# A change to a kernel

A Trainium2 kernel in Tile for eight cores. Each change is traced through the code before it is run; then its result is given, and at the end why.

## The inputs

From the reference program:

~~~python
kernel_name = 'mk_xattn_ffn_d1_seqx_r4_17b2b6'
~~~

The reference program's inputs, by name, type and shape, before any split over the cores:

~~~text
x: bfloat16 [1, 2048, 256]
ctx_1024: bfloat16 [1, 1601, 256]
L0_xattn_w1: bfloat16 [256, 1024]
L0_xattn_b1: bfloat16 [1024]
L0_xattn_w2: bfloat16 [1024, 256]
L0_xattn_b2: bfloat16 [256]
L0_xattn_g1: bfloat16 [256]
L0_xattn_beta1: bfloat16 [256]
L0_xattn_g2: bfloat16 [256]
L0_xattn_beta2: bfloat16 [256]
L0_xattn_g3: bfloat16 [256]
L0_xattn_beta3: bfloat16 [256]
L0_ffn_wg: bfloat16 [8, 256]
L0_ffn_w1: bfloat16 [8, 512, 256]
L0_ffn_w3: bfloat16 [8, 512, 256]
L0_ffn_w2: bfloat16 [8, 256, 512]
~~~

## The kernel

This version passes the check below.

~~~python
import numpy as np
import ml_dtypes
import concourse.bass as bass
import concourse.tile as tile
from concourse import mybir
BF = mybir.dt.bfloat16
F32 = mybir.dt.float32
ACTF = mybir.ActivationFunctionType
ALU = mybir.AluOpType
AX = mybir.AxisListType
EPS = 1e-5
NEG = -30000.0
def input_shard_spec():
    return {}
def kernel(tc: tile.TileContext, ins: dict, outs: list) -> None:
    nc = tc.nc
    out = outs[0]
    x = ins["x"][0, :, :]
    ctx = ins["ctx_1024"][0, :, :]
    P = 128
    D = 256
    NC = 13
    pq_ = np.arange(128)[:, None] - np.arange(128)[None, :]
    incl = np.where(pq_ <= 0, 0.0, NEG)
    excl = np.where(pq_ < 0, 0.0, NEG)
    mask_d = nc.inline_tensor(np.concatenate([incl] * 8 + [excl] * 7, axis=1).astype(ml_dtypes.bfloat16), name="causal")
    identf_d = nc.inline_tensor(np.eye(128).astype(np.float32), name="identity32")
    ident_d = nc.inline_tensor(np.eye(128).astype(ml_dtypes.bfloat16), name="identity")
    pid_s = nc.sync.partition_id()
    from contextlib import ExitStack
    es = ExitStack()
    with es:
        const = es.enter_context(tc.tile_pool(name="const", bufs=1))
        work = es.enter_context(tc.tile_pool(name="work", bufs=3))
        small = es.enter_context(tc.tile_pool(name="small", bufs=6))
        psS = es.enter_context(tc.tile_pool(name="psS", bufs=5, space=bass.MemoryType.PSUM))
        psO = es.enter_context(tc.tile_pool(name="psO", bufs=2, space=bass.MemoryType.PSUM))
        psT = es.enter_context(tc.tile_pool(name="psT", bufs=1, space=bass.MemoryType.PSUM))
        nc.scalar.preload_act_table_set("natural_log_exp_and_others")
        xq = const.tile([P, 2, D], BF, name="xq")
        nc.sync.dma_start(
            out=xq[:],
            in_=x.rearrange("(t p c) d -> p t c d", c=8, p=P)[:, :, bass.ds(pid_s, 1), :].rearrange("p t c d -> p t (c d)"),
        )
        ident = const.tile([P, P], BF, name="ident")
        nc.scalar.dma_start(out=ident[:], in_=ident_d[:, :])
        ct = const.tile([P, 2, 1664], BF, name="ct")
        nc.sync.dma_start_transpose(out=ct[:, :, 0:800], in_=ctx[0:800, :])
        nc.sync.dma_start_transpose(out=ct[:, :, 800:1600], in_=ctx[800:1600, :])
        mask = const.tile([P, 8 * P], BF, name="mask")
        nc.sync.dma_start(out=mask[:], in_=mask_d[:, bass.ds((7 - pid_s) * P, 8 * P)])
        vecs = const.tile([16, P], BF, name="vecs")
        for r, nme, n in ((0, "L0_xattn_g1", 2), (2, "L0_xattn_beta1", 2), (4, "L0_xattn_g2", 2), (6, "L0_xattn_beta2", 2), (8, "L0_xattn_b1", 8)):
            nc.scalar.dma_start(out=vecs[r:r + n, :], in_=ins[nme][:].rearrange("(r p) -> r p", p=P))
        wgn = const.tile([8, D], BF, name="wgn")
        nc.scalar.dma_start(out=wgn[:], in_=ins["L0_ffn_wg"][:, :])
        identf = const.tile([P, P], F32, name="identf")
        nc.scalar.dma_start(out=identf[:], in_=identf_d[:, :])
        ones = const.tile([P, 512], BF, name="ones")
        nc.vector.memset(ones[:], 1.0)
        epst = const.tile([P, 1], F32, name="epst")
        nc.vector.memset(epst[:], EPS)
        mhalf = const.tile([P, 1], F32, name="mhalf")
        nc.vector.memset(mhalf[:], -0.5)
        warm = psO.tile([P, 512], F32, name="o")
        for i in range(14):
            nc.tensor.matmul(warm[:], lhsT=ones[:, 0:P], rhs=ones[:], start=True, stop=True)
        msgv = const.tile([P, 2, D + 2], BF, name="msgv")
        nc.vector.memset(msgv[:, :, D:D + 2], 1.0)
        msgk = const.tile([P, 2, D], BF, name="msgk")
        yv = [const.tile([P, 8, D + 2], BF, name="yv%d" % t) for t in range(2)]
        yT = [const.tile([P, 8, D], BF, name="yT%d" % t) for t in range(2)]
        cv = const.tile([P, NC, D + 2], BF, name="cv")
        nc.vector.memset(cv[:, :, D:D + 1], 1.0)
        count = [0]
        class Unique:
            def tile(self, shape, dtype, name):
                count[0] += 1
                return const.tile(shape, dtype, name="%s_%d" % (name, count[0]))
        one = Unique()
        def stats(src, n):
            mv = one.tile([P, n, 2], F32, name="mv%d" % n)
            for j in range(n):
                st = one.tile([P, 6], F32, name="bst")
                nc.vector.bn_stats(out=st[:], in_=src(j))
                nc.vector.bn_aggr(out=mv[:, j, :], in_=st[:])
            rstd = one.tile([P, n, 1], F32, name="rstd%d" % n)
            nc.scalar.activation(rstd[:], mv[:, :, 1:2], ACTF.Ln, bias=epst[:])
            nc.scalar.activation(rstd[:], rstd[:], ACTF.Exp, scale=-0.5)
            return mv, rstd
        def normalize(dst, src, mv, rstd, j):
            nc.vector.tensor_scalar(out=dst, in0=src, scalar1=mv[:, j, 0:1], scalar2=rstd[:, j, :], op0=ALU.subtract, op1=ALU.mult)
        yf = const.tile([P, 2, D], F32, name="yf")
        dl = const.tile([P, 2, D], BF, name="dl")
        sd = const.tile([P, 2, 1], F32, name="sd")
        junk = const.tile([P, D], BF, name="junk")
        def query(t):
            mv, rs = stats(lambda j: xq[:, t, :], 1)
            normalize(msgv[:, t, 0:D], xq[:, t, :], mv, rs, 0)
            pq = psT.tile([P, 2, P], BF, name="pst")
            for k in range(2):
                nc.tensor.transpose(pq[:, k, :], msgv[:, t, k * P:(k + 1) * P], ident[:])
            nc.vector.tensor_copy(msgk[:, t, :], pq[:].rearrange("p k q -> p (k q)"))
            return mv, rs
        def query_low(t, mv, rs):
            normalize(yf[:, t, :], xq[:, t, :], mv, rs, 0)
            nc.vector.tensor_sub(dl[:, t, :], yf[:, t, :], msgv[:, t, 0:D])
            nc.scalar.activation(junk[:], msgv[:, t, 0:D], ACTF.Square, scale=0.25, accum_out=sd[:, t, :])
        mv0, rs0 = query(0)
        mv1, rs1 = query(1)
        with tc.collective(replica_groups=[list(range(8))], shared_outs=[b[t][:] for b in (yT, yv) for t in range(2)], sems=4) as cc:
            moves = [(yT[0], msgk, 0), (yT[1], msgk, 1), (yv[0], msgv, 0), (yv[1], msgv, 1)]
            for sem, (dst, src, t) in zip(cc.sems, moves):
                cc.remote_dma_broadcast_einops(dst[:], src[:, t, :], remote_sem=sem, repeat="R p f -> S p R f")
            for sem, (dst, src, t) in zip(cc.sems, moves):
                cc.wait_inc(sem, 16, acquire=[dst[:]])
        query_low(0, mv0, rs0)
        query_low(1, mv1, rs1)
        rows = {}
        for nme in ("L0_xattn_g1", "L0_xattn_beta1", "L0_xattn_g2", "L0_xattn_beta2", "L0_xattn_b2", "L0_xattn_g3", "L0_xattn_beta3"):
            tt = const.tile([P, D], BF, name="row_" + nme[9:])
            nc.sync.dma_start(out=tt[:], in_=ins[nme][:][None, :].to_broadcast([P, D]))
            rows[nme[9:]] = tt
        nc.sync.dma_start(out=cv[:, 0:12, 0:D], in_=ctx[0:1536, :].rearrange("(j p) d -> p j d", p=P))
        nc.sync.dma_start(out=cv[0:65, 12, 0:D], in_=ctx[1536:1601, :])
        wf1 = const.tile([P, 2, 1024], BF, name="wf1")
        nc.sync.dma_start(out=wf1[:], in_=ins["L0_xattn_w1"][:, :].rearrange("(k p) f -> p k f", p=P))
        wf2 = const.tile([P, 8, D], BF, name="wf2")
        nc.sync.dma_start(out=wf2[:], in_=ins["L0_xattn_w2"][:, :].rearrange("(k p) d -> p k d", p=P))
        w1t = const.tile([P, 8, 2, 512], BF, name="w1t")
        w3t = const.tile([P, 8, 2, 512], BF, name="w3t")
        w2t = const.tile([P, 8, 4, 256], BF, name="w2t")
        for e in range(8):
            nc.sync.dma_start_transpose(out=w1t[:, e, :, :], in_=ins["L0_ffn_w1"][e, :, :])
            nc.sync.dma_start_transpose(out=w3t[:, e, :, :], in_=ins["L0_ffn_w3"][e, :, :])
            nc.sync.dma_start_transpose(out=w2t[:, e, :, :], in_=ins["L0_ffn_w2"][e, :, :])
        ctail = const.tile([P, 2, 65], BF, name="ctail")
        def ctx_tail():
            pc = psT.tile([P, 2, 66], BF, name="pst")
            for k in range(2):
                nc.tensor.transpose(pc[:, k, 0:65], cv[0:65, 12, k * P:(k + 1) * P], ident[0:65, 0:65])
            nc.vector.tensor_copy(ctail[:], pc[:, :, 0:65])
        class Att:
            def __init__(self, qT, kT, vals, tiles, masked, own=None):
                self.qT, self.kT, self.vals, self.tiles, self.masked, self.own = qT, kT, vals, tiles, masked, own
                self.banks = [tiles[i:i + 4] for i in range(0, len(tiles), 4)]
                self.S = []
                self.run = None
            def scores(self):
                for bk in self.banks:
                    s = psS.tile([P, 4, P], F32, name="s")
                    self.S.append(s)
                    first = True
                    jj0 = self.masked(bk[0][0])
                    if jj0 is not None:
                        nc.tensor.matmul(s[:].rearrange("p a b -> p (a b)"), lhsT=ident[:], rhs=mask[:, 128 * jj0:128 * jj0 + 512], start=True, stop=False)
                        first = False
                    for i, (j, w) in enumerate(bk):
                        for k in range(2):
                            nc.tensor.matmul(s[0:w, i, :], lhsT=self.kT(j, k), rhs=self.qT(k), start=first, stop=(i == len(bk) - 1 and k == 1))
                            first = False
                    w0 = bk[0][1]
                    n = len(bk)
                    if w0 < P:
                        run = self.run
                        nc.vector.tensor_max(run[0:w0, :], s[0:w0, 0, :], run[0:w0, :])
                        continue
                    mx = one.tile([P, P], BF, name="mx")
                    nc.vector.tensor_reduce(out=mx[:], in_=s[:, 0:n, :].rearrange("p k q -> p q k"), axis=AX.X, op=ALU.max)
                    if self.run is None:
                        self.run = mx
                    else:
                        r2 = one.tile([P, P], BF, name="run")
                        nc.vector.tensor_max(r2[:], self.run[:], mx[:])
                        self.run = r2
            def maxes(self):
                pm = psT.tile([P, P], BF, name="pst")
                nc.tensor.transpose(pm[:], self.run[:], ident[:])
                nm = one.tile([P, 1], F32, name="nm")
                nc.vector.tensor_reduce(out=nm[:], in_=pm[:], axis=AX.X, op=ALU.max, negate=True)
                dg = one.tile([P, P], BF, name="dg")
                nc.vector.tensor_scalar_mul(dg[:], ident[:], nm[:])
                if self.own is not None:
                    pd = one.tile([P, 1], F32, name="pd")
                    nb = one.tile([P, 1], F32, name="nmb")
                    nc.vector.tensor_scalar_mul(nb[:], nm[:], 1.0 / 16.0)
                    nc.scalar.activation(pd[:], self.own[0], ACTF.Exp, bias=nb[:])
                    dp = one.tile([P, P], BF, name="dp")
                    nc.vector.tensor_scalar_mul(dp[:], ident[:], pd[:])
                self.p = []
                for b, bk in enumerate(self.banks):
                    w0 = bk[0][1]
                    n = len(bk)
                    s = self.S[b]
                    nc.tensor.matmul(s[0:w0, 0:n, :], lhsT=ones[:, 0:w0], rhs=dg[:, None, :].to_broadcast([P, n, P]), start=False, stop=True, skip_group_check=True)
                    p = one.tile([P, 4, P], BF, name="p")
                    nc.scalar.activation(p[0:w0, 0:n, :], s[0:w0, 0:n, :], ACTF.Exp, scale=1.0 / 16.0)
                    self.p.append(p)
                O = psO.tile([P, 512], F32, name="o")
                idx = 0
                last = len(self.tiles) - 1
                for b, bk in enumerate(self.banks):
                    for i, (j, w) in enumerate(bk):
                        nc.tensor.matmul(O[:, 0:D + 1], lhsT=self.p[b][0:w, i, :], rhs=self.vals(j)[0:w, 0:D + 1], start=(idx == 0), stop=(idx == last))
                        if idx == 0 and self.own is not None:
                            nc.tensor.matmul(O[:, 0:D], lhsT=dp[:], rhs=self.own[1], start=False, stop=False, skip_group_check=True)
                        idx += 1
                return O
        def residual(O, res):
            ri = one.tile([P, 1], F32, name="ri")
            nc.vector.reciprocal(ri[:], O[:, D:D + 1])
            r = one.tile([P, D], F32, name="r")
            nc.vector.scalar_tensor_tensor(out=r[:], in0=O[:, 0:D], scalar=ri[:], in1=res, op0=ALU.mult, op1=ALU.add)
            return r
        def lnorm(r, name, pool=True):
            if pool:
                st = one.tile([P, 6], F32, name="bst")
                nc.vector.bn_stats(out=st[:], in_=r[:])
                mv = one.tile([P, 1, 2], F32, name="mvp")
                nc.vector.bn_aggr(out=mv[:, 0, :], in_=st[:])
                ve = one.tile([P, 1], F32, name="ve")
                nc.vector.tensor_scalar_add(ve[:], mv[:, 0, 1:2], EPS)
                rs = one.tile([P, 1, 1], F32, name="rsp")
                nc.gpsimd.tensor_tensor(out=rs[:, 0, :], in0=ve[:], in1=mhalf[:], op=ALU.pow)
            else:
                mv, rs = stats(lambda j: r[:], 1)
            n = one.tile([P, D], F32, name=name)
            normalize(n[:], r[:], mv, rs, 0)
            return n
        def transposed(n, dst, scale, bias):
            pt = psT.tile([P, 2, P], F32, name="pst")
            for k in range(2):
                nc.tensor.transpose(pt[:, k, :], n[:, k * P:(k + 1) * P], identf[:])
            for k in range(2):
                if scale is None:
                    nc.vector.tensor_copy(dst[:, k, :], pt[:, k, :])
                else:
                    nc.vector.tensor_scalar(out=dst[:, k, :], in0=pt[:, k, :], scalar1=scale(k), scalar2=bias(k), op0=ALU.mult, op1=ALU.add)
        def self_att(t):
            tl = [(j, P) for j in range(8 * t + 8)]
            return Att(
                lambda k: msgk[:, t, k * P:(k + 1) * P],
                lambda j, k: yT[j // 8][:, j % 8, k * P:(k + 1) * P],
                lambda j: yv[j // 8][:, j % 8, :],
                tl, lambda j: j - 8 * t if j >= 8 * t else None, own=(sd[:, t, :], dl[:, t, :]))
        def ln1(t, O):
            r = residual(O, yf[:, t, :])
            n1 = lnorm(r, "n1")
            dst = one.tile([P, 2, P], BF, name="q2T")
            transposed(n1, dst, lambda k: cols[:, k:k + 1], lambda k: cols[:, 2 + k:3 + k])
            y1 = one.tile([P, D], F32, name="y1")
            nc.gpsimd.tensor_mul(y1[:], n1[:], rows["g1"][:])
            nc.gpsimd.tensor_add(y1[:], y1[:], rows["beta1"][:])
            return dst, y1
        y2T = const.tile([P, 2, 2, P], BF, name="y2T")
        ctl = [(j, P) for j in range(12)] + [(12, 65)]
        def cross_att(q2T):
            return Att(
                lambda k: q2T[:, k, :],
                lambda j, k: ct[:, k, j * P:(j + 1) * P] if j < 12 else ctail[:, k, :],
                lambda j: cv[:, j, :], ctl, lambda j: None)
        def ln2(t, O, y1):
            r = residual(O, y1[:])
            n2 = lnorm(r, "n2")
            transposed(n2, y2T[:, :, t, :], lambda k: cols[:, 4 + k:5 + k], lambda k: cols[:, 6 + k:7 + k])
            y2 = one.tile([P, D], F32, name="y2")
            nc.gpsimd.tensor_mul(y2[:], n2[:], rows["g2"][:])
            nc.gpsimd.tensor_add(y2[:], y2[:], rows["beta2"][:])
            nc.gpsimd.tensor_add(y2[:], y2[:], rows["b2"][:])
            return y2
        hT = const.tile([P, 2, 8, P], BF, name="hT")
        x1 = const.tile([P, 2, D], F32, name="x1")
        xb = const.tile([P, 2, D], F32, name="xb")
        xnTf = const.tile([P, 2, 2, P], F32, name="xnTf")
        xnT = const.tile([P, 2, 2, P], BF, name="xnT")
        we = const.tile([P, 2, 8], F32, name="we")
        def ffn(t, y2):
            for h in range(2):
                ph = psO.tile([P, 4, P], F32, name="o")
                for i in range(4):
                    f = 4 * h + i
                    for k in range(2):
                        nc.tensor.matmul(ph[:, i, :], lhsT=wf1[:, k, f * P:(f + 1) * P], rhs=y2T[:, k, t, :], start=(i == 0 and k == 0), stop=(i == 3 and k == 1))
                for i in range(4):
                    f = 4 * h + i
                    if i % 2 == 0:
                        nc.scalar.activation(hT[:, t, f, :], ph[:, i, :], ACTF.Relu, bias=cols[:, 8 + f:9 + f])
                    else:
                        nc.vector.tensor_scalar(out=hT[:, t, f, :], in0=ph[:, i, :], scalar1=cols[:, 8 + f:9 + f], scalar2=0.0, op0=ALU.add, op1=ALU.max)
            F = psO.tile([P, 512], F32, name="o")
            for f in range(8):
                nc.tensor.matmul(F[:, 0:D], lhsT=hT[:, t, f, :], rhs=wf2[:, f, :], start=(f == 0), stop=(f == 7))
            r = one.tile([P, D], F32, name="r")
            nc.vector.tensor_add(r[:], F[:, 0:D], y2[:])
            return r
        def ln34(t, r):
            nc.gpsimd.tensor_add(xb[:, t, :], xq[:, t, :], rows["beta3"][:])
            n3 = lnorm(r, "n3", True)
            t3 = one.tile([P, D], F32, name="t3")
            nc.vector.tensor_mul(t3[:], n3[:], rows["g3"][:])
            nc.vector.tensor_add(x1[:, t, :], t3[:], xb[:, t, :])
            n4 = lnorm(x1[:, t, :], "n4", True)
            pt = psT.tile([P, 2, P], F32, name="pst")
            for k in range(2):
                nc.tensor.transpose(pt[:, k, :], n4[:, k * P:(k + 1) * P], identf[:])
            nc.vector.tensor_copy(xnT[:, t, :, :], pt[:])
            nc.scalar.copy(xnTf[:, t, :, :], pt[:])
        mine = const.tile([P, 2, D], BF, name="mine")
        every = [const.tile([P, 8, D], BF, name="every%d" % t) for t in range(2)]
        ov = out[0, :, :].rearrange("(t p c) d -> p t c d", c=8, p=P)
        def router(t):
            pl = psT.tile([P, 8], F32, name="pst")
            for k in range(2):
                nc.tensor.matmul(pl[:], lhsT=xnTf[:, t, k, :], rhs=wgT[:, k, :], start=(k == 0), stop=(k == 1))
            lg = one.tile([P, 8], F32, name="lg")
            nc.vector.tensor_copy(lg[:], pl[:])
            mx8 = one.tile([P, 8], F32, name="mx8")
            nc.vector.max(mx8[:], lg[:])
            df = one.tile([P, 1], F32, name="df")
            nc.vector.tensor_sub(df[:], mx8[:, 0:1], mx8[:, 1:2])
            th = one.tile([P, 1], F32, name="th")
            nc.scalar.activation(th[:], df[:], ACTF.Tanh, scale=0.5)
            w2 = one.tile([P, 1], F32, name="w2")
            nc.vector.tensor_scalar(out=w2[:], in0=th[:], scalar1=-0.5, scalar2=0.5, op0=ALU.mult, op1=ALU.add)
            wa = one.tile([P, 8], F32, name="wa")
            nc.vector.tensor_scalar(out=wa[:], in0=lg[:], scalar1=mx8[:, 1:2], scalar2=w2[:], op0=ALU.is_ge, op1=ALU.mult)
            wb = one.tile([P, 8], F32, name="wb")
            nc.vector.tensor_scalar(out=wb[:], in0=lg[:], scalar1=mx8[:, 0:1], scalar2=th[:], op0=ALU.is_ge, op1=ALU.mult)
            nc.vector.tensor_add(we[:, t, :], wa[:], wb[:])
        def up(t, e):
            p1 = psS.tile([P, 4, P], F32, name="s")
            p3 = psS.tile([P, 4, P], F32, name="s")
            for pp_, wt in ((p1, w1t), (p3, w3t)):
                for i in range(4):
                    for k in range(2):
                        nc.tensor.matmul(pp_[:, i, :], lhsT=wt[:, e, k, i * P:(i + 1) * P], rhs=xnT[:, t, k, :], start=(i == 0 and k == 0), stop=(i == 3 and k == 1))
            gT = work.tile([P, 4, P], BF, name="gT")
            gf = gT[:].rearrange("p a b -> p (a b)")
            p1f = p1[:].rearrange("p a b -> p (a b)")
            p3f = p3[:].rearrange("p a b -> p (a b)")
            s1 = work.tile([P, 4 * P], BF, name="s1")
            nc.scalar.activation(s1[:], p1f, ACTF.Silu)
            nc.vector.tensor_mul(gf, p3f, s1[:])
            return gT
        def down(t, e, gT):
            py = psS.tile([P, 512], F32, name="s")
            for i in range(4):
                nc.tensor.matmul(py[:, 0:D], lhsT=gT[:, i, :], rhs=w2t[:, e, i, :], start=(i == 0), stop=(i == 3))
            last = e == 7
            nc.vector.scalar_tensor_tensor(out=mine[:, t, :] if last else x1[:, t, :], in0=py[:, 0:D], scalar=we[:, t, e:e + 1], in1=x1[:, t, :], op0=ALU.mult, op1=ALU.add)
        def send(t):
            with tc.collective(replica_groups=[list(range(8))], shared_outs=[every[t][:]], sems=1) as cc:
                (recv,) = cc.sems
                cc.remote_dma_broadcast_einops(every[t][:], mine[:, t, :], remote_sem=recv, repeat="R p f -> S p R f")
                cc.wait_inc(recv, 16, acquire=[every[t][:]])
            nc.sync.dma_start(out=ov[:, t, :, :], in_=every[t][:])
        with tc.high_priority(5000):
            a0 = self_att(0)
            a0.scores()
            O = a0.maxes()
        a1 = self_att(1)
        a1.scores()
        pv = psT.tile([P, 16], BF, name="pst")
        nc.tensor.transpose(pv[:], vecs[:], ident[0:16, 0:16])
        cols = const.tile([P, 16], F32, name="cols")
        nc.vector.tensor_copy(cols[:], pv[:, 0:16])
        wgT = const.tile([P, 2, 8], F32, name="wgT")
        pw = psT.tile([P, 2, 8], BF, name="pst")
        for k in range(2):
            nc.tensor.transpose(pw[:, k, :], wgn[:, k * P:(k + 1) * P], ident[0:8, 0:8])
        nc.vector.tensor_copy(wgT[:], pw[:])
        ctx_tail()
        with tc.high_priority(5000):
            q20, y10 = ln1(0, O)
            c0 = cross_att(q20)
            c0.scores()
        O = a1.maxes()
        q21, y11 = ln1(1, O)
        with tc.high_priority(5000):
            O = c0.maxes()
            y20 = ln2(0, O, y10)
        c1 = cross_att(q21)
        c1.scores()
        with tc.high_priority(5000):
            r = ffn(0, y20)
        O = c1.maxes()
        sil = one.tile([P, 1], F32, name="sil")
        nc.scalar.activation(sil[0:64, :], c1.p[-1][0:64, 0, 0:1], ACTF.Silu)
        with tc.high_priority(5000):
            ln34(0, r)
            router(0)
        y21 = ln2(1, O, y11)
        ln34(1, ffn(1, y21))
        router(1)
        pend = None
        for t in range(2):
            for e in range(8):
                gT = up(t, e)
                if pend is not None:
                    down(*pend)
                    if pend[1] == 7:
                        send(pend[0])
                pend = (t, e, gT)
        down(*pend)
        send(1)
~~~

## The check

Each version is built for the chip and then run in the instruction-level simulator with its race detector on. The run must end, and the outputs must be finite and agree with the reference within bounds. A version can fail by a data race, a semaphore race, a deadlock, NaN or inf, wrong values, a read of memory that it has not written, or a refusal by the build. The simulator fills memory that was never written with NaN and refuses most reads of bytes that still belong to an earlier tile. Tile gives a tile its slot at its first write; tiles of one tag take their slots in the order in which the code first writes them, while other ready work may be reordered; a deadlock over slots is found when the kernel is built.

## Change 1, to the kernel above

~~~diff
--- before.py
+++ after.py
@@ -37,6 +37,7 @@
         psO = es.enter_context(tc.tile_pool(name="psO", bufs=2, space=bass.MemoryType.PSUM))
         psT = es.enter_context(tc.tile_pool(name="psT", bufs=1, space=bass.MemoryType.PSUM))
         nc.scalar.preload_act_table_set("natural_log_exp_and_others")
+        es.enter_context(tc.manual_schedule(engines={mybir.EngineType.SP}))
         xq = const.tile([P, 2, D], BF, name="xq")
         nc.sync.dma_start(
             out=xq[:],
@@ -44,18 +45,20 @@
         )
         ident = const.tile([P, P], BF, name="ident")
         nc.scalar.dma_start(out=ident[:], in_=ident_d[:, :])
-        ct = const.tile([P, 2, 1664], BF, name="ct")
-        nc.sync.dma_start_transpose(out=ct[:, :, 0:800], in_=ctx[0:800, :])
-        nc.sync.dma_start_transpose(out=ct[:, :, 800:1600], in_=ctx[800:1600, :])
         mask = const.tile([P, 8 * P], BF, name="mask")
         nc.sync.dma_start(out=mask[:], in_=mask_d[:, bass.ds((7 - pid_s) * P, 8 * P)])
         vecs = const.tile([16, P], BF, name="vecs")
         for r, nme, n in ((0, "L0_xattn_g1", 2), (2, "L0_xattn_beta1", 2), (4, "L0_xattn_g2", 2), (6, "L0_xattn_beta2", 2), (8, "L0_xattn_b1", 8)):
-            nc.scalar.dma_start(out=vecs[r:r + n, :], in_=ins[nme][:].rearrange("(r p) -> r p", p=P))
+            nc.gpsimd.dma_start(out=vecs[r:r + n, :], in_=ins[nme][:].rearrange("(r p) -> r p", p=P))
         wgn = const.tile([8, D], BF, name="wgn")
-        nc.scalar.dma_start(out=wgn[:], in_=ins["L0_ffn_wg"][:, :])
+        nc.gpsimd.dma_start(out=wgn[:], in_=ins["L0_ffn_wg"][:, :])
         identf = const.tile([P, P], F32, name="identf")
-        nc.scalar.dma_start(out=identf[:], in_=identf_d[:, :])
+        nc.gpsimd.dma_start(out=identf[:], in_=identf_d[:, :])
+        rows = {}
+        for nme in ("L0_xattn_g1", "L0_xattn_beta1", "L0_xattn_g2", "L0_xattn_beta2", "L0_xattn_b2", "L0_xattn_g3", "L0_xattn_beta3"):
+            tt = const.tile([P, D], BF, name="row_" + nme[9:])
+            nc.sync.dma_start(out=tt[:], in_=ins[nme][:][None, :].to_broadcast([P, D]))
+            rows[nme[9:]] = tt
         ones = const.tile([P, 512], BF, name="ones")
         nc.vector.memset(ones[:], 1.0)
         epst = const.tile([P, 1], F32, name="epst")
@@ -116,11 +119,9 @@
                 cc.wait_inc(sem, 16, acquire=[dst[:]])
         query_low(0, mv0, rs0)
         query_low(1, mv1, rs1)
-        rows = {}
-        for nme in ("L0_xattn_g1", "L0_xattn_beta1", "L0_xattn_g2", "L0_xattn_beta2", "L0_xattn_b2", "L0_xattn_g3", "L0_xattn_beta3"):
-            tt = const.tile([P, D], BF, name="row_" + nme[9:])
-            nc.sync.dma_start(out=tt[:], in_=ins[nme][:][None, :].to_broadcast([P, D]))
-            rows[nme[9:]] = tt
+        ct = const.tile([P, 2, 1664], BF, name="ct")
+        nc.sync.dma_start_transpose(out=ct[:, :, 0:800], in_=ctx[0:800, :])
+        nc.sync.dma_start_transpose(out=ct[:, :, 800:1600], in_=ctx[800:1600, :])
         nc.sync.dma_start(out=cv[:, 0:12, 0:D], in_=ctx[0:1536, :].rearrange("(j p) d -> p j d", p=P))
         nc.sync.dma_start(out=cv[0:65, 12, 0:D], in_=ctx[1536:1601, :])
         wf1 = const.tile([P, 2, 1024], BF, name="wf1")
@@ -218,10 +219,8 @@
                 nc.vector.bn_stats(out=st[:], in_=r[:])
                 mv = one.tile([P, 1, 2], F32, name="mvp")
                 nc.vector.bn_aggr(out=mv[:, 0, :], in_=st[:])
-                ve = one.tile([P, 1], F32, name="ve")
-                nc.vector.tensor_scalar_add(ve[:], mv[:, 0, 1:2], EPS)
                 rs = one.tile([P, 1, 1], F32, name="rsp")
-                nc.gpsimd.tensor_tensor(out=rs[:, 0, :], in0=ve[:], in1=mhalf[:], op=ALU.pow)
+                nc.gpsimd.tensor_scalar(out=rs[:, 0, :], in0=mv[:, 0, 1:2], scalar1=EPS, scalar2=-0.5, op0=ALU.add, op1=ALU.pow)
             else:
                 mv, rs = stats(lambda j: r[:], 1)
             n = one.tile([P, D], F32, name=name)
@@ -234,8 +233,10 @@
             for k in range(2):
                 if scale is None:
                     nc.vector.tensor_copy(dst[:, k, :], pt[:, k, :])
+                elif k == 0:
+                    nc.vector.tensor_scalar(out=dst[:, k, :], in0=pt[:, k, :], scalar1=scale(k), scalar2=bias(k), op0=ALU.mult, op1=ALU.add)
                 else:
-                    nc.vector.tensor_scalar(out=dst[:, k, :], in0=pt[:, k, :], scalar1=scale(k), scalar2=bias(k), op0=ALU.mult, op1=ALU.add)
+                    nc.scalar.activation(dst[:, k, :], pt[:, k, :], ACTF.Identity, scale=scale(k), bias=bias(k))
         def self_att(t):
             tl = [(j, P) for j in range(8 * t + 8)]
             return Att(
@@ -354,12 +355,16 @@
                 cc.remote_dma_broadcast_einops(every[t][:], mine[:, t, :], remote_sem=recv, repeat="R p f -> S p R f")
                 cc.wait_inc(recv, 16, acquire=[every[t][:]])
             nc.sync.dma_start(out=ov[:, t, :, :], in_=every[t][:])
-        with tc.high_priority(5000):
+        def first():
+            return tc.high_priority(5000)
+        with first():
             a0 = self_att(0)
             a0.scores()
-            O = a0.maxes()
         a1 = self_att(1)
         a1.scores()
+        with first():
+            O0 = a0.maxes()
+        O1 = a1.maxes()
         pv = psT.tile([P, 16], BF, name="pst")
         nc.tensor.transpose(pv[:], vecs[:], ident[0:16, 0:16])
         cols = const.tile([P, 16], F32, name="cols")
@@ -370,26 +375,26 @@
             nc.tensor.transpose(pw[:, k, :], wgn[:, k * P:(k + 1) * P], ident[0:8, 0:8])
         nc.vector.tensor_copy(wgT[:], pw[:])
         ctx_tail()
-        with tc.high_priority(5000):
-            q20, y10 = ln1(0, O)
+        with first():
+            q20, y10 = ln1(0, O0)
             c0 = cross_att(q20)
             c0.scores()
-        O = a1.maxes()
-        q21, y11 = ln1(1, O)
-        with tc.high_priority(5000):
-            O = c0.maxes()
-            y20 = ln2(0, O, y10)
+        q21, y11 = ln1(1, O1)
+        with first():
+            O0 = c0.maxes()
         c1 = cross_att(q21)
         c1.scores()
-        with tc.high_priority(5000):
-            r = ffn(0, y20)
-        O = c1.maxes()
+        with first():
+            y20 = ln2(0, O0, y10)
+        O1 = c1.maxes()
         sil = one.tile([P, 1], F32, name="sil")
         nc.scalar.activation(sil[0:64, :], c1.p[-1][0:64, 0, 0:1], ACTF.Silu)
-        with tc.high_priority(5000):
+        with first():
+            r = ffn(0, y20)
+        y21 = ln2(1, O1, y11)
+        with first():
             ln34(0, r)
             router(0)
-        y21 = ln2(1, O, y11)
         ln34(1, ffn(1, y21))
         router(1)
         pend = None
~~~

### Trace

1. The hunks, in order.
- `tc.manual_schedule(engines={mybir.EngineType.SP})` is entered on `es`; it affects the SP queue.
- The two `ct` transposes leave the head. The `vecs`, `wgn` and `identf` loads move from scalar to gpsimd. The `rows` loads move up.
- `ct` and its transposes now follow the first collective.
- `lnorm` drops `ve`; `rs` comes from one gpsimd `tensor_scalar` (add, pow).
- `transposed` does k=0 on vector and k=1 on scalar with `ACTF.Identity`, both from tag "pst".
- The driver defines `first()`, splits `O` into `O0` and `O1`, and reorders scores, maxes, ln2 and ffn. Tags "o" (2 slots) and "pst" (1) get a new first-write order; tag "s" (5) keeps its order.

2. SP in program order: could an early SP entry need something written later? The queue holds `xq`, `mask`, seven `rows`, any SP part of the collective, two `ct` transposes, `cv` twice, `wf1`, `wf2`, 24 expert transposes, then the output stores. Every load reads an input or inline tensor and writes a bufs=1 tile with its own name, so none waits for a slot. The stores need `every[t]`, whose inputs come from all the loads ahead of them. The collective needs `msgk` and `msgv`, which need `xq` and `ident`, and `ident` is still loaded from scalar. No wait points backwards along this queue. The builder's treatment of `manual_schedule` is not printed.

3. Transposes beside remote writes: the Trainium skill's debugging page on hangs says crossbar transposes in flight with remote writes can hang the DMA rings. The `ct` transposes used to precede the first collective and now follow it, as the `w1t` ones already did. Tile serializes transposes against remote-DMA sends, and `cc.wait_inc(sem, 16, acquire=[dst[:]])` stands before them. `send(0)` comes after every transpose. All transposes remain on the one SP stream, so no second transposing stream appears.

4. Moved reads of `ct`: the first reader is `kT` in `cross_att`, `ct[:, k, j * P:(j + 1) * P]` for j up to 11, so columns 0 to 1535. The writes cover 0 to 1599. Columns 1600 to 1663 are never read, and tile 12 goes through `ctail`. The name `ct` is bound before `cross_att` is called.

5. gpsimd loads: `vecs` rows 0-1, 2-3, 4-5, 6-7 and 8-15 are all written, and `nc.tensor.transpose(pv[:], vecs[:], ident[0:16, 0:16])` reads all 16. Source and destination are both bf16 tiles as before; `identf` is F32 to F32. DRAM to SBUF from Pool is an ordinary SWDGE copy, and Tile makes the semaphores.

6. `lnorm`: `in0=mv[:, 0, 1:2]` is [P,1] F32 in SBUF, and `rs[:, 0, :]` is [P,1] F32 in SBUF. No PSUM operand reaches gpsimd. The arithmetic is (var + EPS) to the power -0.5, as before. `pow` was already a Pool operation here through `tensor_tensor`; the Trainium skill does not say whether it is listed for Pool `tensor_scalar`, and nothing printed refuses it. `mhalf` is left written and unread, which harms nothing.

7. `transposed`: the scalar instruction computes func(scale·in + bias). The `scale(k)` and `bias(k)` operands are `cols` slices, [P,1] F32 in SBUF. The ScalarE page permits per-partition pointers for both, and the formula equals mult-then-add. For ln1, k=1 reads `cols[:, 1:2]` and `cols[:, 3:4]`; for ln2, columns 5 and 7; all lie inside the 16 written. The destination is bf16 SBUF. Could vector reading `pt[:, 0, :]` collide with scalar reading `pt[:, 1, :]`? Both lie in one 1 KiB region of one bank, and reads against reads do collide. Tile serializes same-bank pairs of two engines within a tensor, so the two are ordered.

8. Tag "s", 5 slots. `a0.scores()` takes 2 (8 tiles in fours). `a1.scores()` has 16 tiles, so 4 banks: the first three fill slots 3 to 5 and the fourth needs one of a0's. An a0 bank is freed by the Exp in `a0.maxes()`, which is now written after `a1.scores()`. Does this close a cycle? `a0.maxes` needs `run` from a0's two banks, a "pst" slot, an "o" slot, `dg`, and `sd` and `dl` from `query_low`. None comes from a1's fourth bank. It is high priority and other ready work may be reordered, so it can issue first.
The same dependence was already present before: `c0.scores` (4 banks) was written ahead of `a1.maxes` while a1 held 4.

9. Later "s" tiles: c0's 4 banks come after `a1.maxes`, c1's 4 after `c0.maxes`, and `up` after `c1.maxes`. In c1, banks 1 to 4 wait only on Exps written earlier. Banks in total remain 5+2+1 = 8.

10. Tag "pst", 1 slot. The order is pq0, pq1, pm(a0), pm(a1), pv, pw, pc, pt(ln1 0), pt(ln1 1), pm(c0), pt(ln2 0), pm(c1), pt(ln2 1), pt(ln34 0), pl, and so on. pm(a1) needs all four a1 banks, which need a0's Exps, which need pm(a0), earlier in the list. pc needs `cv`, a load only. pt(ln1 1) needs O1 of a1, whose pm is earlier. pm(c0) needs c0's scores, from q20 and `ctail`, both earlier. pm(c1) needs q21, from pt(ln1 1). pt(ln2 1) needs c1's O. No entry needs a later one.

11. Tag "o", 2 slots. The order is warm, O(a0), O(a1), O(c0), O(c1), ph, ph, F for t=0, then t=1. O(c0) follows `residual(O0)` in ln1(0); O(c1) follows ln1(1)'s residual. ph takes O(c0)'s slot after ln2(0)'s residual. The second ph needs the first ph's reads or O(c1)'s residual in `ln2(1, O1, y11)`. That residual depends on y11 and c1 only, not on `ffn(0)`, so either slot frees. F follows likewise.

12. Names and values. `O0` is a0's until `ln1(0, O0)`, then c0's for `ln2(0, O0, y10)`. `O1` is a1's for ln1(1), then c1's for ln2(1). `r` is bound by `ffn(0, y20)` before `ln34(0, r)`. `sil` reads `c1.p` after `c1.maxes`. `cols` is bound before ln1. The start=False matmul in `maxes` lands in the same tile's bank, where its own scores set the bits, so interleaving with other banks changes nothing.

13. Weighing: the riskiest new dependence is a1's fourth bank waiting on a0's later-written Exp, closed by `O0 = a0.maxes()` needing nothing of a1. The unprinted remainder is how `manual_schedule` and Pool `pow` are taken by the builder. No printed line leads to a fault, so the forecast is a pass.

Verdict before the run: it passes the check (chance of passing: 79 in 100).

### Result

The version was refused by the build.

~~~text
AssertionError: tensor_scalar on nc.gpsimd: op0=add and op1=pow must each be one of bypass, add, subtract, mult, max, min, is_equal, is_gt, is_ge, is_le, is_lt, the Pool engine's TENSOR_SCALAR op set (neuron-cc: NCC_IXCG966 "Instruction engine check failed (Pool)"; a bit-vector op pair is a Vector-engine-only form there, NCC_IBIR766). not_equal and the bit-vector ops run on nc.vector.tensor_scalar; divide, pow, mod and abs_max on neither engine's tensor_scalar
~~~

## Trying a fix

Step 6 of the trace names this line and leaves `pow` on Pool `tensor_scalar` open. The message settles it: `op1=pow` is outside the Pool set, while `op0=add` is inside. The fused line in `lnorm` is the only such call; the repair restores `ve` and the Pool `tensor_tensor` with `mhalf`.

~~~diff
--- before.py
+++ after.py
@@ -221,5 +221,7 @@
                 nc.vector.bn_aggr(out=mv[:, 0, :], in_=st[:])
                 rs = one.tile([P, 1, 1], F32, name="rsp")
-                nc.gpsimd.tensor_scalar(out=rs[:, 0, :], in0=mv[:, 0, 1:2], scalar1=EPS, scalar2=-0.5, op0=ALU.add, op1=ALU.pow)
+                ve = one.tile([P, 1], F32, name="ve")
+                nc.vector.tensor_scalar_add(ve[:], mv[:, 0, 1:2], EPS)
+                nc.gpsimd.tensor_tensor(out=rs[:, 0, :], in0=ve[:], in1=mhalf[:], op=ALU.pow)
             else:
                 mv, rs = stats(lambda j: r[:], 1)
~~~

The three restored lines stood in the passing kernel, so the `pow` form is known to build, and `mhalf` is still written. The eight small `ve` tiles were there before, so the space total is no larger. What the refusal may have hidden is later: the slots of tag "s" with `a0.maxes()` written after `a1.scores()`, the manual order on SP around the collective and the stores, and `ACTF.Identity` with `cols` pointers. The trace found no cycle there, so a pass is likelier than not. Chance of passing: 77 in 100.

The patched version passed the check.

The run confirms that the restored `ve` and Pool `tensor_tensor` lines cure the fault, and that the slot order, the SP order and `ACTF.Identity` in `transposed` pass this check as well; the patched version was not run on a chip. The patch gives up one part of the change, the fused add and power in `lnorm`, and keeps the rest. The printed code shows no other place to mend.

## Why change 1 failed

The message itself gives the deciding rule: each op of a Pool `tensor_scalar` must belong to that form's own set, and a power is outside it. The same message bars it on Vector's `tensor_scalar`, so another engine would not have helped. Before the change, the addition stood alone on Vector, and the power used the two-tensor Pool form with a constant tile as its exponent, which the build accepts.

On a chip. The build refuses this version, so no program exists and nothing reaches a chip.

The trace in hindsight. Step 6 went wrong. It reached the deciding instruction, checked shapes, dtypes and the absence of PSUM, then carried legality over from another instruction: "`pow` was already a Pool operation here through `tensor_tensor`". It closed on "nothing printed refuses it", and so took silence as permission.

The printed code held a hint. The passing `lnorm` spent a separate vector add and a whole constant tile, `mhalf`, filled with -0.5, on a power whose exponent is one scalar. That detour suggests that the scalar form was unavailable. It does not prove it: the op list itself stands only in the message.

Step 13 then ranked a slot wait in tag "s" as the riskiest new dependence and mentioned Pool `pow` only as a remainder, so the 79 was too high. The refusal reported nothing about the schedule. The pass of the patched version, which leaves the schedule of the change in place, bears out the conclusion of steps 8 to 11 that no slot wait closes a cycle, and shows that the two readers of `pt` in step 7 pass the check.

Step 3 named `cc.wait_inc(sem, 16, acquire=[dst[:]])` as standing before the `ct` transposes: that call itself executes nothing and holds no engine; this core's later reads and writes of the `yT` and `yv` tiles wait for the count.

To carry over. When a change puts an ALU op into another instruction form or onto another engine, as a fusion does, check each ALU op against the set that this instruction form takes on that engine: here `pow`, which built in a Pool `tensor_tensor`, is refused in `tensor_scalar`.
